# Two-layer bf16-split softmax attention with gating, a recurrence and an MLP

A Trainium2 kernel in raw Bass, and a series of changes to it. Each change is traced through the code, then its result is given.

For each batch the kernel runs an attention stage with gated outputs, a recurrence with an MLP, and a second attention stage, with every engine following its own instruction stream and semaphores ordering them. Queries and keys are split into three bf16 parts, stored to DRAM and reloaded as 96 product rows of `q6` and `k6`; three further rows of `q6` hold the split negated row maximum, against rows of 1.0 in `k6`. The tensor engine fills a ring of three PSUM banks with score tiles, the vector engine reduces them to `pmax`, and `split_max` turns each chunk's maxima into `mparts`. One ring element per chunk transposes `mparts` into a ring bank, the vector engine copies it to `mrow`, and the sync engine loads it into `q6`. `scores`, the exponentials and `products` then run per key tile, with values passing through the four slots of `v_ring`.

## The inputs

The reference program's inputs, by name, type and shape:

~~~text
L0_attn_x: float32 [4, 2048, 256]
L0_attn_Wk: float32 [256, 256]
L0_attn_Wv: float32 [256, 256]
L0_attn_Wr: float32 [256, 256]
L0_attn_Wo: float32 [256, 256]
L0_attn_time_decay: float32 [256]
L0_attn_time_first: float32 [256]
L0_attn_mixer_scale: float32 [256]
L0_attn_Wfc: float32 [1024, 256]
L0_attn_Wmlp: float32 [256, 1024]
L0_attn_mlp_scale: float32 [256]
L0_ffn_Wq: float32 [256, 256]
L0_ffn_bq: float32 [256]
L0_ffn_Wk: float32 [256, 256]
L0_ffn_bk: float32 [256]
L0_ffn_Wv: float32 [256, 256]
L0_ffn_bv: float32 [256]
L0_ffn_Wp: float32 [256, 256]
L0_ffn_bp: float32 [256]
L0_ffn_Wr: float32 [15, 256]
L0_ffn_br: float32 [15]
L0_ffn_Ws: float32 [2, 256]
L0_ffn_bs: float32 [2]
L0_ffn_temperature: float32 [16, 1, 1]
L0_ffn_query_embedding: float32 [16, 1, 16]
~~~

## The kernel

This version passes the check below. Parts that the changes do not touch are left out, as marked.

~~~python
from contextlib import ExitStack
import concourse.bass as bass
from concourse import mybir
F32 = mybir.dt.float32
BF16 = mybir.dt.bfloat16
ACT = mybir.ActivationFunctionType
ALU = mybir.AluOpType
AX = mybir.AxisListType
P = 128
D = 256
KIN = D // P
H, HD = 16, 16
HPG = 4
HG = H // HPG
CH = 512
TPC = CH // P
HID = 1024
HT = HID // P
NGATE, NSH = 15, 2
TOPK = 3
LN_EPS, RMS_EPS = 1e-5, 1e-6
LEAD = 3
Q_PART = (0, 0, 1, 0, 2, 1)
K_PART = (0, 1, 0, 2, 0, 1)
NPROD = len(Q_PART)
ROWS = NPROD * HD
AUG = ROWS + 3
VSLOTS = 4
E_BANK, O_BANK, M_BANK = 0, 4, 5
M_BANKS = 3
class Steps:
    def __init__(self, sem, per_batch):
        self.sem, self.per_batch, self.n = sem, per_batch, 0
    def did(self, ins):
        ins.then_inc(self.sem, 1)
        self.n += 1
        return self.n
    def wait(self, eng, b, n=None):
        eng.wait_ge(self.sem, b * self.per_batch + (self.n if n is None else n))
def build(nc, io, B, S, totals):
    C = S // CH
    KT = S // P
    U = KT
    NC = HG * C
    assert S % CH == 0 and U > LEAD and NC > 2
    RING_PRO = 4 * (U + LEAD) + 1
    RING_BODY = 4 * U + 1
    RING_STAGE = RING_PRO + (NC - 1) * RING_BODY
    MT_PRO, MT_BODY = 4 * U + 3, 4 * (U - LEAD) + 3
    counts = {}
    with ExitStack() as ctx:
        def sb(name, shape, dt=F32):
            return ctx.enter_context(nc.sbuf_tensor(name, shape, dt))
        def sem(name):
            return ctx.enter_context(nc.semaphore(name))
        ident = sb("ident", [P, P])
        ident_bf = sb("ident_bf", [P, P], BF16)
        wq, wk, wv = (sb(n, [P, KIN, D]) for n in ("wq", "wk", "wv"))
        NOUT = D + NGATE + NSH
# ... lines 60 to 66 left out
        bk = sb("bk", [P, KIN])
        temp = sb("temp", [P, 4, H])
        mixs, mlps = sb("mixs", [P, D]), sb("mlps", [P, D])
        decay = sb("decay", [P, 2, KIN])
        mhalf = sb("mhalf", [P, 2 * H])
        x_res = sb("x_res", [P, KT, D])
        bn = sb("bn", [P, KT, 6])
        mv = sb("mv", [P, KT, 2])
        rstd = sb("rstd", [P, KT])
        msq = sb("msq", [P, KT])
        k6 = sb("k6", [P, 2 * HPG * S], BF16)
        v_ring = sb("v_ring", [P, VSLOTS, HPG, 2 * HD])
        pmax = sb("pmax", [P, HPG * TPC * C])
        negm = sb("negm", [P, 2, HPG * TPC])
        mparts = sb("mparts", [P, 3 * HPG * TPC], BF16)
        mrow = sb("mrow", [3 * HPG * TPC, P], BF16)
        rden = sb("rden", [P, KT, H])
        rnorm = sb("rnorm", [P, 2, 2, 2 * H])
        NG = NGATE + NSH
        lg = sb("lg", [P, KT, NG])
        gsm = sb("gsm", [P, 8, KT])
        sw = sb("sw", [P, KT, NSH])
        top = sb("top", [P, KT, 8])
        R = HT * CH
        work = sb("work", [P, 6 * R])
        assert KT * D <= R and HPG * S <= 2 * R
        def region(first, words=KT * D):
            return work[:, first * R:first * R + words]
        q6 = region(0, HPG * S).bitcast(BF16)
        o_t = region(2, HG * S)
        prob = region(4, 2 * HPG * CH).rearrange("p (s h q) -> p s h q", s=2, h=HPG)
        v_all = region(5).rearrange("p (t d) -> p t d", d=D)
        xn_t = region(2).rearrange("p (k t) -> p k t", k=KIN)
# ... lines 100 to 114 left out
        x1 = region(5).rearrange("p (t d) -> p t d", d=D)
        ksb = sb("ksb", [P, 2, CH])
        st = sb("st", [P, 2, KIN, CH + 1])
        hid = region(3, 2 * R).rearrange("p (a h t) -> p a h t", a=2, h=HT)
        z_relu = ksb
        ps = ctx.enter_context(nc.psum_tensor("ps", [P, 8, CH], F32))
        k_scr = nc.dram_tensor("k_scr", [3, D, S], BF16, kind="Internal").ap()
        q_scr = nc.dram_tensor("q_scr", [3, D, S], BF16, kind="Internal").ap()
# ... lines 123 to 140 left out
        v_slot, pv_done, o_copied = sem("v_slot"), sem("pv_done"), sem("o_copied")
        max_ready, max_free, m_step = sem("max_ready"), sem("max_free"), sem("m_step")
        mrow_ready, mrow_in = sem("mrow_ready"), sem("mrow_in")
        on_ps, hn_ready, ht_ps, ht_sb, y_ps, y_read = (
# ... lines 145 to 157 left out
        NCONST = 24
        def waited(eng):
            eng.nop(nofuse=True)
        @block.sync
        def _(sp):
            def tiles(w, n):
                return w.rearrange("(k p) n -> p k n", k=n)
# ... lines 165 to 182 left out
            ]:
                sp.dma_start(dst, src).then_inc(consts_in, 16)
            def load_operands(s, hg):
                half = (hg % 2) * HPG * S
                for r in range(NPROD):
                    for op, scr, part in ((k6, k_scr, K_PART[r]), (q6, q_scr, Q_PART[r])):
                        sp.dma_start(
                            op[HD * r:HD * r + HD, half:half + HPG * S].rearrange("d (h t) -> d h t", h=HPG),
                            scr[part, hg * HPG * HD:(hg + 1) * HPG * HD, :].rearrange("(h d) t -> d h t", h=HPG),
                        ).then_inc(ops_loaded, 16)
            def ffn(s):
                for c in range(C):
                    for kt in range(KIN):
                        sp.wait_ge(k_parts, s * KIN * C + KIN * c + kt + 1)
                        sp.dma_start(k_scr[:, kt * P:(kt + 1) * P, c * CH:(c + 1) * CH].rearrange("r p t -> p r t"),
                                     kst[:, kt, :, :]).then_inc(k_stored[kt], 16)
                    for kt in range(KIN):
                        sp.wait_ge(q_parts, s * KIN * C + KIN * c + kt + 1)
                        sp.dma_start(q_scr[:, kt * P:(kt + 1) * P, c * CH:(c + 1) * CH].rearrange("r p t -> p r t"),
                                     qst[:, kt, :, :]).then_inc(q_stored[kt], 16)
                for stored in (*k_stored, *q_stored):
                    sp.wait_ge(stored, (s + 1) * 16 * C)
                load_operands(s, 0)
                sp.wait_ge(ops_loaded, 32 * NPROD * (s * HG + 1))
                load_operands(s, 1)
                def load_mrow(ch):
                    sp.wait_ge(mrow_ready, s * NC + ch + 1)
                    at = ((ch // C) % 2) * (HPG * S) + (ch % C) * CH
                    for r in range(3):
                        for h in range(HPG):
                            sp.dma_start(q6[ROWS + r:ROWS + r + 1, bass.ds(at + h * S, CH)]
                                         .rearrange("o (x q) -> o x q", q=P),
                                         mrow[(r * HPG + h) * TPC:(r * HPG + h + 1) * TPC, :]).then_inc(mrow_in, 16)
                load_mrow(0)
                for hg in range(HG):
                    with sp.Fori(0, C if hg < HG - 1 else C - 1) as c:
                        load_mrow(hg * C + c + 1)
                    if hg + 2 < HG:
                        sp.wait_ge(qk_ready, 2 * U * (s * NC + (hg + 1) * C))
                        sp.wait_ge(ops_loaded, 32 * NPROD * (s * HG + hg + 2))
                        load_operands(s, hg + 2)
            with sp.Fori(0, B) as b:
                xb = io["x"][bass.ds(b, 1), :, :].rearrange("o (t p) d -> p (o t) d", p=P)
                ob = io["out"][bass.ds(b, 1), :, :].rearrange("o (t p) d -> p (o t) d", p=P)
                for c in range(C):
                    sp.wait_ge(x_out[c], b * 16)
                    sp.dma_start(x_res[:, c * TPC:(c + 1) * TPC, :], xb[:, c * TPC:(c + 1) * TPC, :])\
                      .then_inc(x_in[c], 16)
                for layer in range(2):
                    ffn(b * 2 + layer)
                for c in range(C):
                    sp.wait_ge(x_final, b * C + c + 1)
                    sp.dma_start(ob[:, c * TPC:(c + 1) * TPC, :], x_res[:, c * TPC:(c + 1) * TPC, :])\
                      .then_inc(x_out[c], 16)
            for c in range(C):
                sp.wait_ge(x_out[c], B * 16)
        @block.gpsimd
        def _(gp):
# ... lines 241 to 243 left out
            gp.wait_ge(pool_setup, 2)
            gp.memset(k6[ROWS:AUG, :], 1.0).then_inc(pool_setup, 1)
            gp.wait_ge(pool_setup, 3)
            gp.wait_ge(setup_done, 1)
            def inv_sqrt(b, out, src, mul, add, n):
                pool.did(gp.tensor_scalar(out, src, mul, add, ALU.mult, ALU.add))
                pool.wait(gp, b)
                return gp.tensor_tensor(out, out, mhalf[:, 0:n], ALU.pow)
            def ffn(b, s):
                gp.wait_ge(var_ready, s + 1)
                waited(gp)
                inv_sqrt(b, rstd[:, :], mv[:, :, 1], 1.0, LN_EPS, KT).then_inc(rstd_ready, 1)
                for c in range(C):
                    for a in range(2):
                        gp.wait_ge(q_sq, s * 2 * C + 2 * c + a + 1)
                        pool.did(gp.tensor_tensor(rnorm[:, a, 1, :], rnorm[:, a, 0, :], mhalf[:, :], ALU.pow))
                        pool.wait(gp, b)
                        gp.tensor_tensor(rnorm[:, a, 0, :].rearrange("p (t h) -> p t h", h=H),
                                         rnorm[:, a, 1, :].rearrange("p (t h) -> p t h", h=H),
                                         temp[:, 0:1, :].broadcast_to([P, 2, H]), ALU.mult).then_inc(q_rn, 1)
                    for a in range(KIN):
                        gp.wait_ge(k_read, s * KIN * C + KIN * c + a + 1)
                        pool.did(gp.tensor_tensor(kf[:, a, :], kf[:, a, :], kst[:, a, 0, :], ALU.subtract))
                        pool.wait(gp, b)
                        waited(gp)
                        pool.did(gp.tensor_copy(kst[:, a, 1, :], kf[:, a, :]))
                        pool.wait(gp, b)
                        gp.tensor_tensor(kst[:, a, 2, :], kf[:, a, :], kst[:, a, 1, :], ALU.subtract)\
                          .then_inc(k_parts, 1)
                gp.wait_ge(xn_ready, (s + 1) * C)
                gp.tensor_tensor(x_res[:, :, :], x_res[:, :, :],
                                 bp[:, :].unsqueeze(1).broadcast_to([P, KT, D]), ALU.add).then_inc(bp_added, 1)
                gp.wait_ge(v_read, (s + 1) * 2 * C)
                waited(gp)
                def v_slots(ch, g0):
                    group = gp.snap((ch // C) * (HPG * HD)) if not isinstance(ch, int) else (ch // C) * HPG * HD
                    for u in range(U):
                        gp.wait_ge(pv_done, g0 + u + 1)
                        waited(gp)
                        gp.tensor_copy(v_ring[:, u % VSLOTS, :, 0:HD],
                                       v_all[:, u, bass.ds(group, HPG * HD)]
                                       .rearrange("p (h d) -> p h d", h=HPG)).then_inc(v_slot, 1)
                with gp.Fori(0, NC) as i:
                    v_slots(i, (s * NC + i) * U)
            with gp.Fori(0, B) as b:
                pool.n = 0
                ffn(b, b * 2)
                gp.wait_ge(a_var, b + 1)
                waited(gp)
                inv_sqrt(b, rstd[:, :], mv[:, :, 1], 1.0, LN_EPS, KT).then_inc(a_rstd, 1)
                gp.wait_ge(sq_done, b * KT + KT)
                waited(gp)
                inv_sqrt(b, msq[:, :], msq[:, :], 1.0 / D, RMS_EPS, KT).then_inc(rms_ready, 1)
                for c in range(C):
                    for kt in range(KIN):
                        gp.wait_ge(r_exp, b * KIN * C + KIN * c + kt + 1)
                        waited(gp)
                        r = rt[:, kt, c * CH:(c + 1) * CH]
                        gp.tensor_scalar(r, r, 1.0, None, ALU.add).then_inc(r_den, 1)
                gp.wait_ge(sq2_done, b * KT + KT)
                waited(gp)
                inv_sqrt(b, msq[:, :], msq[:, :], 1.0 / D, RMS_EPS, KT).then_inc(rms2_ready, 1)
                ffn(b, b * 2 + 1)
            counts["pool"] = pool.n
        @block.scalar
        def _(act):
            act.wait_ge(setup_step, 2)
# ... lines 311 to 318 left out
            def transposed(b_c, ps_sem, sb_sem, dst, c):
                for kt in range(KIN):
                    act.wait_ge(ps_sem, b_c * KIN + kt + 1)
                    act.copy(dst[:, kt, c * CH:(c + 1) * CH], ps[:, kt, :]).then_inc(sb_sem, 1)
            def ffn(b, s):
                def parts(c, bank, kind_ps, n0, f, stage, stored, bias, done):
                    for a in range(KIN):
                        act.wait_ge(kind_ps, n0 + a + 1)
                        if c >= 1:
                            act.wait_ge(stored[a], (s * C + c) * 16)
                        act.activation(f[:, a, :], ps[:, bank + a, :], ACT.Identity,
                                       bias=bias[:, a:a + 1] if bias is not None else 0.0)
                        act.activation(stage[:, a, 0, :], ps[:, bank + a, :], ACT.Identity,
                                       bias=bias[:, a:a + 1] if bias is not None else 0.0).then_inc(done, 1)
                transposed(s * C, xt_ps, xt_sb, xn_t, 0)
                for c in range(C):
                    n0 = s * KIN * C + KIN * c
                    parts(c, 4, k_ps, n0, kf, kst, k_stored, bk, k_read)
                    if c + 1 < C:
                        transposed(s * C + c + 1, xt_ps, xt_sb, xn_t, c + 1)
                    parts(c, 0, qt_ps, n0, qf, qst, q_stored, None, qt_read)
                def chunk(i):
                    n = s * NC + i
                    for u in range(U):
                        for half in range(2):
                            act.wait_ge(qk_ready, 2 * (n * U + u) + half + 1)
                            if half == 0:
                                act.wait_ge(pv_done, n * U + u - 1 + VSLOTS)
                            act.activation(prob[:, u % 2, 2 * half:2 * half + 2, :],
                                           ps[:, E_BANK + 2 * half:E_BANK + 2 * half + 2, :], ACT.Exp)\
                               .then_inc(exp_done, 1)
                    act.wait_ge(pv_done, n * U + U + VSLOTS)
                    act.copy(o_t[:, bass.ds(i * CH, CH)], ps[:, O_BANK, :]).then_inc(o_copied, 1)
                with act.Fori(0, NC) as i:
                    chunk(i)
                for t in range(KT):
                    if t % 2 == 0:
                        p = t // 2
                        act.wait_ge(ht_ps, s * (KT // 2) + p + 1)
                        act.copy(h_t[:, :, t * P:(t + 2) * P],
                                 ps[:, 2 + p % 2, :].rearrange("p (k t) -> p k t", k=KIN)).then_inc(ht_sb, 1)
                        if p == 0:
                            continue
                    for tt in ((t - 2, t - 1) if t % 2 == 0 else ()):
                        read_y(s, tt)
                for tt in (KT - 2, KT - 1):
                    read_y(s, tt)
                act.wait_ge(gate_in, s + 1)
                act.activation(lg[:, :, :], lg[:, :, :], ACT.Exp).then_inc(gate_exp, 1)
            def read_y(s, t):
                act.wait_ge(y_ps, s * KT + t + 1)
                act.copy(y[:, t, :], ps[:, 4 + t % 4, 0:D])
                act.copy(lg[:, t, :], ps[:, 4 + t % 4, D:NOUT]).then_inc(y_read, 1)
# ... lines 372 to 397 left out
                def square(n):
                    c, j = divmod(n, HT)
                    act.wait_ge(fc_read, b * HT * C + n + 1)
                    if c >= 2:
                        act.wait_ge(out_ps, b * 2 * C + 2 * (c - 1))
                    act.activation(hid[:, c % 2, j, :], z_relu[:, j % 2, :], ACT.Square, scale=0.5)\
                       .then_inc(hid_ready, 1)
# ... lines 405 to 418 left out
        def _(ve):
# ... lines 420 to 440 left out
            def statistics(b, src, signal, arrived=None):
                ready = []
                for t in range(KT):
                    if arrived is not None and t % TPC == 0:
                        ve.wait_ge(x_in[t // TPC], (b + 1) * 16)
                    ready.append(dve.did(ve.bn_stats(bn[:, t, :], src[:, t, :])))
                for t in range(KT):
                    dve.wait(ve, b, ready[t])
                    waited(ve)
                    ins = ve.bn_aggr(mv[:, t, :], bn[:, t, :])
                ins.then_inc(signal, 1)
            def heads(ap, t):
                return ap.rearrange("p (t h d) -> p t h d", t=t, h=H)
            def ffn(b, s, layer):
                statistics(b, x_res, var_ready, arrived=True if layer == 0 else None)
                ve.wait_ge(rstd_ready, s + 1)
                for t in range(KT):
                    ins = ve.tensor_scalar(xn[:, t, :], x_res[:, t, :], mv[:, t, 0:1], rstd[:, t:t + 1],
                                           ALU.subtract, ALU.mult)
                    if t % TPC == TPC - 1:
                        ins.then_inc(xn_ready, 1)
                for c in range(C):
# ... lines 463 to 476 left out
                    for a in range(2):
                        n = s * 2 * C + 2 * c + a
                        ve.wait_ge(v_ps, n + 1)
                        ve.tensor_tensor(v_all[:, c * TPC + 2 * a:c * TPC + 2 * a + 2, :],
                                         ps[:, 6 + a, :].rearrange("p (t d) -> p t d", t=2),
                                         bv[:, :].unsqueeze(1).broadcast_to([P, 2, D]), ALU.add).then_inc(v_read, 1)
# ... lines 483 to 493 left out
                          .then_inc(q_done, 1)
                    for a in range(KIN):
                        ve.wait_ge(qt_read, s * KIN * C + KIN * c + a + 1)
                        k1 = dve.did(ve.tensor_tensor(qf[:, a, :], qf[:, a, :], qst[:, a, 0, :], ALU.subtract))
                        dve.wait(ve, b, k1)
                        k2 = dve.did(ve.tensor_copy(qst[:, a, 1, :], qf[:, a, :]))
                        dve.wait(ve, b, k2)
                        ve.tensor_tensor(qst[:, a, 2, :], qf[:, a, :], qst[:, a, 1, :], ALU.subtract)\
                          .then_inc(q_parts, 1)
                def elements(base, first, count, mt, chain, tile0):
                    tile = tile0
                    for e in range(count):
                        bank = M_BANK + e % M_BANKS
                        ve.wait_ge(max_ready, base + e + 1)
                        if e == mt:
                            ve.wait_ge(mrow_in, 16 * 3 * HPG * chain)
                            ve.tensor_copy(mrow[:, :], ps[0:3 * HPG * TPC, bank, 0:P // 2].bitcast(BF16))\
                              .then_inc(mrow_ready, 1)
                            ve.wait_ge(mrow_ready, chain + 1)
                            ve.sem_inc(max_free, 1)
                            continue
                        ve.tensor_reduce(pmax[:, tile:tile + 1], ps[:, bank, :], AX.X, ALU.max).then_inc(max_free, 1)
                        tile += 1
                        if tile == HPG * TPC * C:
                            split_max(chain, base + e + 1)
                            tile = 0
                def split_max(n, taken):
                    k = 5 * n
                    parts = mparts[:, :].rearrange("p (r x) -> p r x", r=3)
                    ve.wait_ge(max_free, taken)
                    ve.tensor_reduce(negm[:, 0, :], pmax[:, :].rearrange("p (x c) -> p x c", c=C), AX.X, ALU.max,
                                     negate=True).then_inc(m_step, 1)
                    ve.wait_ge(m_step, k + 1)
                    ve.tensor_copy(parts[:, 0, :], negm[:, 0, :]).then_inc(m_step, 1)
                    ve.wait_ge(m_step, k + 2)
                    ve.tensor_tensor(negm[:, 1, :], negm[:, 0, :], parts[:, 0, :], ALU.subtract).then_inc(m_step, 1)
                    ve.wait_ge(m_step, k + 3)
                    ve.tensor_copy(parts[:, 1, :], negm[:, 1, :]).then_inc(m_step, 1)
                    ve.wait_ge(m_step, k + 4)
                    ve.tensor_tensor(parts[:, 2, :], negm[:, 1, :], parts[:, 1, :], ALU.subtract).then_inc(m_step, 1)
                    ve.wait_ge(m_step, k + 5)
                elements(s * RING_STAGE, 0, RING_PRO, MT_PRO, s * NC, 0)
                with ve.Fori(0, NC - 1) as i:
                    elements(s * RING_STAGE + RING_PRO + i * RING_BODY, 0, RING_BODY, MT_BODY, s * NC + i + 1, 4 * LEAD)
                for t in range(KT):
                    ve.wait_ge(on_ps, s * KT + t + 1)
                    o = ps[:, t % 2, :].rearrange("p (h e) -> p h e", h=H)
                    k1 = dve.did(ve.reciprocal(rden[:, t, :].unsqueeze(2), o[:, :, HD:HD + 1]))
                    dve.wait(ve, b, k1)
                    ve.tensor_tensor(hn[:, t, :].rearrange("p (h d) -> p h d", h=H), o[:, :, 0:HD],
                                     rden[:, t, :].unsqueeze(2).broadcast_to([P, H, HD]), ALU.mult)\
                      .then_inc(hn_ready, 1)
                ve.wait_ge(y_read, (s + 1) * KT)
                def link(ins):
                    dve.did(ins)
                    dve.wait(ve, b)
# ... lines 550 to 553 left out
                link(ve.tensor_reduce(col[1], shared, AX.X, ALU.max))
                link(ve.tensor_tensor(routed, routed, col[0].broadcast_to([P, KT, NGATE]), ALU.subtract))
                ve.tensor_tensor(shared, shared, col[1].broadcast_to([P, KT, NSH]), ALU.subtract).then_inc(gate_in, 1)
                ve.wait_ge(gate_exp, s + 1)
                link(ve.tensor_reduce(col[2], routed, AX.X, ALU.add))
                dve.did(ve.tensor_reduce(col[3], shared, AX.X, ALU.add))
                for t in range(KT):
                    last = ve.max(top[:, t, :], lg[:, t, 0:NGATE])
                link(last)
                link(ve.tensor_reduce(col[4], top[:, :, 0:TOPK], AX.X, ALU.add))
                link(ve.reciprocal(gsm[:, 2:4, :], gsm[:, 2:4, :]))
# ... lines 565 to 571 left out
                for t in range(KT):
                    last = ve.scalar_tensor_tensor(x_res[:, t, :], y[:, t, :], gsm[:, 7, t:t + 1], x_res[:, t, :],
                                                   ALU.mult, ALU.add)
                    if layer == 1 and t % TPC == TPC - 1:
                        last.then_inc(x_final, 1)
                if layer == 0:
                    link(last)
            def recurrence(b):
                statistics(b, x_res, a_var)
                ve.wait_ge(a_rstd, b + 1)
                for t in range(KT):
                    ve.tensor_scalar(x1[:, t, :], x_res[:, t, :], mv[:, t, 0:1], rstd[:, t:t + 1],
                                     ALU.subtract, ALU.mult).then_inc(x1_ready, 1)
                ve.wait_ge(rms_ready, b + 1)
                for t in range(KT):
                    last = ve.tensor_scalar(n1[:, t, :], x1[:, t, :], msq[:, t:t + 1], None, ALU.mult)
                    if t % TPC == TPC - 1:
                        last.then_inc(n1_ready, 1)
                def add_mix(c):
                    for a in range(2):
                        ve.wait_ge(mix_ps, b * 2 * C + 2 * c + a + 1)
                        x = x1[:, c * TPC + 2 * a:c * TPC + 2 * a + 2, :]
                        ve.tensor_tensor(x, x, ps[:, a, :].rearrange("p (t d) -> p t d", t=2), ALU.add)\
                          .then_inc(x2_ready, 1)
# ... lines 596 to 625 left out
                for t in range(KT):
                    last = ve.tensor_scalar(n1[:, t, :], x1[:, t, :], msq[:, t:t + 1], None, ALU.mult)
                    if t % TPC == TPC - 1:
                        last.then_inc(n2_ready, 1)
                for c in range(C):
                    xs = x_res[:, c * TPC:(c + 1) * TPC, :]
                    dve.did(ve.tensor_tensor(xs, xs, x1[:, c * TPC:(c + 1) * TPC, :], ALU.add))
                def add_out(c):
                    for a in range(2):
                        ve.wait_ge(out_ps, b * 2 * C + 2 * c + a + 1)
                        x = x_res[:, c * TPC + 2 * a:c * TPC + 2 * a + 2, :]
                        dve.wait(ve, b)
                        ve.tensor_tensor(x, x, ps[:, 6 + a, :].rearrange("p (t d) -> p t d", t=2), ALU.add)\
                          .then_inc(out_read, 1)
# ... lines 640 to 655 left out
        def _(pe):
            pe.wait_ge(setup_done, 1)
            def transposes(c, src, ready, ready_at, signal, banks=(0, 1)):
                pe.wait_ge(ready, ready_at)
                for kt in range(KIN):
                    for j in range(TPC):
                        last = pe.transpose(ps[:, banks[kt], j * P:(j + 1) * P],
                                            src[:, c * TPC + j, kt * P:(kt + 1) * P], ident[:, :])
                    last.then_inc(signal, 1)
            def natural(c, a, w, acts, bank, signal):
                for j in range(2):
                    t = c * TPC + 2 * a + j
                    for kt in range(KIN):
                        last = pe.matmul(ps[:, bank, j * D:(j + 1) * D], acts[:, kt, t * P:(t + 1) * P], w[:, kt, :],
                                         start=kt == 0, stop=kt == KIN - 1)
                last.then_inc(signal, 1)
            def columns(c, m, w, acts, bank):
                for kt in range(KIN):
                    last = pe.matmul(ps[:, bank, :], w[:, kt, m * P:(m + 1) * P], acts[:, kt, c * CH:(c + 1) * CH],
                                     start=kt == 0, stop=kt == KIN - 1)
                return last
            def ffn(s):
                transposes(0, xn, xn_ready, s * C + 1, xt_ps)
                for c in range(C):
# ... lines 680 to 699 left out
                    for kt in range(KIN):
                        for j in range(TPC):
                            a, t = divmod(j, 2)
                            last = pe.transpose(ps[:, kt, j * P:(j + 1) * P],
                                                qn[:, a, t * D + kt * P:t * D + (kt + 1) * P], ident[:, :])
                        last.then_inc(qt_ps, 1)
                n = (s + 1) * 2 * C
                for sm in (qt_read, k_read, v_read):
                    pe.wait_ge(sm, n)
                def offsets(ch):
                    at_k = ((ch // C) % 2) * (HPG * S)
                    at_q = at_k + (ch % C) * CH
                    return (at_k, at_q) if isinstance(ch, int) else (pe.snap(at_k), pe.snap(at_q))
                def scores(at, u, half, n):
                    pe.wait_ge(exp_done, 2 * (n * U + u) + half + 1)
                    for h in (2 * half, 2 * half + 1):
                        last = pe.matmul(ps[:, E_BANK + h, :], k6[0:AUG, bass.ds(at[0] + h * S + u * P, P)],
                                         q6[0:AUG, bass.ds(at[1] + h * S, CH)], start=True, stop=True)
                    last.then_inc(qk_ready, 1)
                def element(base, e, mt, m_at, at, tile):
                    back = e - M_BANKS + 1 if e >= M_BANKS else (-1, 0, -2)[e]
                    if not (mt == MT_PRO and e < M_BANKS):
                        pe.wait_ge(max_free, base + back)
                    bank = M_BANK + e % M_BANKS
                    if e == mt:
                        pe.wait_ge(m_step, 5 * m_at + 5)
                        waited(pe)
                        pe.transpose(ps[0:3 * HPG * TPC, bank, 0:P // 2].bitcast(BF16), mparts[:, :], ident_bf[:, :])\
                          .then_inc(max_ready, 1)
                        return
                    x, kc = divmod(tile, C)
                    h, qt = divmod(x, TPC)
                    pe.matmul(ps[:, bank, :], q6[0:ROWS, bass.ds(at[1] + h * S + qt * P, P)],
                              k6[0:ROWS, bass.ds(at[0] + h * S + kc * CH, CH)], start=True, stop=True)\
                      .then_inc(max_ready, 1)
                def products(u, n):
                    pe.wait_ge(exp_done, 2 * (n * U + u) + 4)
                    pe.wait_ge(v_slot, n * U + u + 1)
                    if u == 0:
                        pe.wait_ge(o_copied, n)
                    for h in range(HPG):
                        last = pe.matmul(ps[32 * h:32 * h + 2 * HD, O_BANK, :], v_ring[:, u % VSLOTS, h, :],
                                         prob[:, u % 2, h, :], start=u == 0, stop=u == U - 1)
                    last.then_inc(pv_done, 1)
                NT = HPG * TPC * C
                pe.wait_ge(ops_loaded, 32 * NPROD * (s * HG + 1))
                at0, at1 = offsets(0), offsets(1)
                tile = 0
                for e in range(RING_PRO):
                    first = e < NT
                    if e == NT and 1 // C > 0:
                        pe.wait_ge(ops_loaded, 32 * NPROD * (s * HG + 2))
                    element(s * RING_STAGE, e, MT_PRO, s * NC, at0 if first else at1, tile % NT)
                    tile += e != MT_PRO
                pe.wait_ge(mrow_in, 16 * 3 * HPG * (s * NC + 1))
                for half in range(2):
                    scores(at0, 0, half, s * NC)
                with pe.Fori(0, NC - 1) as i:
                    n = s * NC + i
                    here, ahead, ahead2 = offsets(i), offsets(i + 1), offsets((i + 2) % NC)
                    base = s * RING_STAGE + RING_PRO + i * RING_BODY
                    tile, e = 4 * LEAD, 0
                    for u in range(U):
                        if u == U - 1:
                            pe.wait_ge(mrow_in, 16 * 3 * HPG * (n + 2))
                        for half in range(2):
                            if u < U - 1:
                                scores(here, u + 1, half, n)
                            else:
                                scores(ahead, 0, half, n + 1)
                            for _ in range(2 + (u == U - 1 and half == 1)):
                                if tile == NT:
                                    pe.wait_ge(ops_loaded, 32 * NPROD * (s * HG + ((i + 2) % NC) // C + 1))
                                element(base, e, MT_BODY, n + 1, ahead if tile < NT else ahead2, tile % NT)
                                tile += e != MT_BODY
                                e += 1
                        products(u, n)
                n = s * NC + NC - 1
                at = offsets(NC - 1)
                for u in range(U):
                    if u < U - 1:
                        for half in range(2):
                            scores(at, u + 1, half, n)
                    products(u, n)
                pe.wait_ge(o_copied, (s + 1) * NC)
                pe.wait_ge(max_free, (s + 1) * RING_STAGE)
                def turn(t):
                    if t >= 2:
                        pe.wait_ge(hn_ready, s * KT + t - 1)
                    for hg in range(HG):
                        last = pe.transpose(ps[:, t % 2, hg * P:(hg + 1) * P], o_t[:, hg * S + t * P:hg * S + (t + 1) * P],
                                            ident[:, :])
                    last.then_inc(on_ps, 1)
                def back(p):
                    pe.wait_ge(hn_ready, s * KT + 2 * p + 2)
                    if p >= 2:
                        pe.wait_ge(ht_sb, s * (KT // 2) + p - 1)
                    for j in range(2):
                        for kt in range(KIN):
                            last = pe.transpose(ps[:, 2 + p % 2, kt * 2 * P + j * P:kt * 2 * P + (j + 1) * P],
                                                hn[:, 2 * p + j, kt * P:(kt + 1) * P], ident[:, :])
                    last.then_inc(ht_ps, 1)
                def project(t):
                    pe.wait_ge(ht_sb, s * (KT // 2) + t // 2 + 1)
                    if t >= 4:
                        pe.wait_ge(y_read, s * KT + t - 3)
                    for kt in range(KIN):
                        last = pe.matmul(ps[:, 4 + t % 4, 0:NOUT], h_t[:, kt, t * P:(t + 1) * P], wprs[:, kt, :],
                                         start=kt == 0, stop=kt == KIN - 1)
                    last.then_inc(y_ps, 1)
                turn(0)
                turn(1)
# ... lines 812 to 822 left out
            def recurrence(b):
                transposes(0, n1, n1_ready, b * C + 1, nt_ps)
                def mix(c):
                    pe.wait_ge(rw_ready, b * KIN * C + KIN * (c + 1))
                    if c + 2 < C:
                        pe.wait_ge(nt_sb, b * KIN * C + KIN * (c + 3))
                    else:
                        pe.wait_ge(nt_sb, (b + 1) * KIN * C)
                    for a in range(2):
                        if c >= 1:
                            pe.wait_ge(x2_ready, b * 2 * C + 2 * (c - 1) + a + 1)
                        natural(c, a, ao, rw, a, mix_ps)
# ... lines 835 to 853 left out
                def down(c):
                    pe.wait_ge(hid_ready, b * HT * C + HT * (c + 1))
                    for a in range(2):
                        if c >= 1:
                            pe.wait_ge(out_read, b * 2 * C + 2 * (c - 1) + a + 1)
                        for j in range(2):
                            t = 2 * a + j
                            for m in range(HT):
                                last = pe.matmul(ps[:, 6 + a, j * D:(j + 1) * D], hid[:, c % 2, m, t * P:(t + 1) * P],
                                                 wmlp[:, m, :], start=m == 0, stop=m == HT - 1)
                        last.then_inc(out_ps, 1)
                for c in range(C):
                    pe.wait_ge(mt_sb, b * KIN * C + KIN * (c + 1))
# ... lines 867 to 882 left out
def kernel(**inputs):
# ... lines 884 to 887 left out
    def arr(name):
        return np.asarray(inputs[name])
    def turned(name):
        return np.ascontiguousarray(arr(name).T)
    def columns_of(*names):
        return np.ascontiguousarray(np.stack([arr(n).reshape(2, 128).T for n in names], axis=1))
# ... lines 894 to 908 left out
    B, S, _ = host["x"].shape
    def program(totals):
        nc = bacc.Bacc("TRN2", target_bir_lowering=False, num_devices=1)
        io = {n: nc.dram_tensor(f"in_{n}", a.shape, _mybir.dt.from_np(a.dtype), kind="ExternalInput").ap()
              for n, a in host.items()}
        io["out"] = nc.dram_tensor("out_0", host["x"].shape, _mybir.dt.float32, kind="ExternalOutput").ap()
        return nc, build(nc, io, B, S, totals)
# ... lines 916 to 921 left out
~~~

## The check

Each version is built for the chip and then run in the instruction-level simulator with its race detector on. The run must end, and the outputs must be finite and agree with the reference within bounds. A version can fail by a data race (a PSUM bank conflict among them), a semaphore race, a deadlock, NaN or inf, wrong values, a read of memory that it has not written, or a refusal by the build. The simulator fills memory that was never written with NaN and refuses most reads of bytes that still belong to an earlier tile.

## Change 1, to the kernel above

~~~diff
--- before.py
+++ after.py
@@ -279,7 +279,6 @@
                     group = gp.snap((ch // C) * (HPG * HD)) if not isinstance(ch, int) else (ch // C) * HPG * HD
                     for u in range(U):
                         gp.wait_ge(pv_done, g0 + u + 1)
-                        waited(gp)
                         gp.tensor_copy(v_ring[:, u % VSLOTS, :, 0:HD],
                                        v_all[:, u, bass.ds(group, HPG * HD)]
                                        .rearrange("p (h d) -> p h d", h=HPG)).then_inc(v_slot, 1)
@@ -289,10 +288,8 @@
                 pool.n = 0
                 ffn(b, b * 2)
                 gp.wait_ge(a_var, b + 1)
-                waited(gp)
                 inv_sqrt(b, rstd[:, :], mv[:, :, 1], 1.0, LN_EPS, KT).then_inc(a_rstd, 1)
                 gp.wait_ge(sq_done, b * KT + KT)
-                waited(gp)
                 inv_sqrt(b, msq[:, :], msq[:, :], 1.0 / D, RMS_EPS, KT).then_inc(rms_ready, 1)
                 for c in range(C):
                     for kt in range(KIN):
~~~

The change deletes the `waited(gp)` no-op after the `pv_done` wait in `v_slots` and the ones after the `a_var` and `sq_done` waits. Two things are to be checked: whether each `gp.tensor_copy` into `v_ring` is still ordered after the `products` that read its slot, and whether each `inv_sqrt` is still ordered after the writes to `mv` and `msq` and earlier reads of `rstd`.

`waited` is `eng.nop(nofuse=True)`, with no `then_inc` and no wait of its own. `gp.wait_ge(pv_done, g0 + u + 1)` still stands before the copy on the same queue, the form already printed at `gp.wait_ge(q_sq, ...)`, where a `tensor_tensor` follows directly. `products` raises `pv_done` on its last matmul, and matmuls complete in program order. Scalar's end-of-chunk threshold, `n * U + U + VSLOTS`, puts the count four ahead of the products. With G = g0 + u, the wait for G + 1 means products 0 to G - 4 have finished. U is 4C, so the slot is G % 4 and its previous reader is product G - 4: the order holds.

`statistics` raises `a_var` on the `bn_aggr` for the last t, at the end of a strict FIFO queue, and Pool still waits for b + 1. The stage's `xn` reads of `rstd` are covered earlier, by Pool's own `gp.wait_ge(xn_ready, (s + 1) * C)`. The `sq_done` wait still demands all KT counts of the batch before `msq` is touched. Inside `inv_sqrt`, `pool.wait` separates the two instructions. Every dependency keeps its wait.

Verdict: it passes the check.

Result: the version passed the check.

## Change 2, to the kernel above

~~~diff
--- before.py
+++ after.py
@@ -79,7 +79,7 @@
         pmax = sb("pmax", [P, HPG * TPC * C])
         negm = sb("negm", [P, 2, HPG * TPC])
         mparts = sb("mparts", [P, 3 * HPG * TPC], BF16)
-        mrow = sb("mrow", [3 * HPG * TPC, P], BF16)
+        mrow = sb("mrow", [3 * HPG, CH], BF16)
         rden = sb("rden", [P, KT, H])
         rnorm = sb("rnorm", [P, 2, 2, 2 * H])
         NG = NGATE + NSH
@@ -207,12 +207,9 @@
                 load_operands(s, 1)
                 def load_mrow(ch):
                     sp.wait_ge(mrow_ready, s * NC + ch + 1)
-                    at = ((ch // C) % 2) * (HPG * S) + (ch % C) * CH
-                    for r in range(3):
-                        for h in range(HPG):
-                            sp.dma_start(q6[ROWS + r:ROWS + r + 1, bass.ds(at + h * S, CH)]
-                                         .rearrange("o (x q) -> o x q", q=P),
-                                         mrow[(r * HPG + h) * TPC:(r * HPG + h + 1) * TPC, :]).then_inc(mrow_in, 16)
+                    rows = q6[ROWS:AUG, :].rearrange("r (g t) -> r g t", t=S)
+                    sp.dma_start(rows[:, bass.ds(((ch // C) % 2) * HPG, HPG), bass.ds((ch % C) * CH, CH)],
+                                 mrow[:, :]).then_inc(mrow_in, 16)
                 load_mrow(0)
                 for hg in range(HG):
                     with sp.Fori(0, C if hg < HG - 1 else C - 1) as c:
@@ -506,8 +503,8 @@
                         bank = M_BANK + e % M_BANKS
                         ve.wait_ge(max_ready, base + e + 1)
                         if e == mt:
-                            ve.wait_ge(mrow_in, 16 * 3 * HPG * chain)
-                            ve.tensor_copy(mrow[:, :], ps[0:3 * HPG * TPC, bank, 0:P // 2].bitcast(BF16))\
+                            ve.wait_ge(mrow_in, 16 * chain)
+                            ve.tensor_copy(mrow[:, :], ps[0:3 * HPG, bank, 0:CH // 2].bitcast(BF16))\
                               .then_inc(mrow_ready, 1)
                             ve.wait_ge(mrow_ready, chain + 1)
                             ve.sem_inc(max_free, 1)
@@ -519,18 +516,19 @@
                             tile = 0
                 def split_max(n, taken):
                     k = 5 * n
-                    parts = mparts[:, :].rearrange("p (r x) -> p r x", r=3)
+                    parts = mparts[:, :].rearrange("p (q r h) -> p r h q", r=3, h=HPG)
+                    neg = [negm[:, j, :].rearrange("p (h q) -> p h q", h=HPG) for j in range(2)]
                     ve.wait_ge(max_free, taken)
                     ve.tensor_reduce(negm[:, 0, :], pmax[:, :].rearrange("p (x c) -> p x c", c=C), AX.X, ALU.max,
                                      negate=True).then_inc(m_step, 1)
                     ve.wait_ge(m_step, k + 1)
-                    ve.tensor_copy(parts[:, 0, :], negm[:, 0, :]).then_inc(m_step, 1)
+                    ve.tensor_copy(parts[:, 0, :, :], neg[0]).then_inc(m_step, 1)
                     ve.wait_ge(m_step, k + 2)
-                    ve.tensor_tensor(negm[:, 1, :], negm[:, 0, :], parts[:, 0, :], ALU.subtract).then_inc(m_step, 1)
+                    ve.tensor_tensor(neg[1], neg[0], parts[:, 0, :, :], ALU.subtract).then_inc(m_step, 1)
                     ve.wait_ge(m_step, k + 3)
-                    ve.tensor_copy(parts[:, 1, :], negm[:, 1, :]).then_inc(m_step, 1)
+                    ve.tensor_copy(parts[:, 1, :, :], neg[1]).then_inc(m_step, 1)
                     ve.wait_ge(m_step, k + 4)
-                    ve.tensor_tensor(parts[:, 2, :], negm[:, 1, :], parts[:, 1, :], ALU.subtract).then_inc(m_step, 1)
+                    ve.tensor_tensor(parts[:, 2, :, :], neg[1], parts[:, 1, :, :], ALU.subtract).then_inc(m_step, 1)
                     ve.wait_ge(m_step, k + 5)
                 elements(s * RING_STAGE, 0, RING_PRO, MT_PRO, s * NC, 0)
                 with ve.Fori(0, NC - 1) as i:
@@ -751,7 +749,7 @@
                         pe.wait_ge(ops_loaded, 32 * NPROD * (s * HG + 2))
                     element(s * RING_STAGE, e, MT_PRO, s * NC, at0 if first else at1, tile % NT)
                     tile += e != MT_PRO
-                pe.wait_ge(mrow_in, 16 * 3 * HPG * (s * NC + 1))
+                pe.wait_ge(mrow_in, 16 * (s * NC + 1))
                 for half in range(2):
                     scores(at0, 0, half, s * NC)
                 with pe.Fori(0, NC - 1) as i:
@@ -761,7 +759,7 @@
                     tile, e = 4 * LEAD, 0
                     for u in range(U):
                         if u == U - 1:
-                            pe.wait_ge(mrow_in, 16 * 3 * HPG * (n + 2))
+                            pe.wait_ge(mrow_in, 16 * (n + 2))
                         for half in range(2):
                             if u < U - 1:
                                 scores(here, u + 1, half, n)
~~~

The change reshapes `mrow` to twelve rows of `CH`, loads it into `q6` with one DMA, reorders `mparts`, and rescales the `mrow_in` waits. Two things are to be checked: whether the transpose in `element` writes the `ps` rows and columns that the copy into `mrow` reads, and whether the `load_mrow` DMA places each row of `mrow` at its part and head in `q6`.

The transpose in `element` is untouched: it writes `ps[0:3 * HPG * TPC, bank, 0:P // 2]`, 48 rows of 64 words, or 128 bf16 columns. The new copy reads `ps[0:3 * HPG, bank, 0:CH // 2]`, 12 rows of 256 words. Words 64 to 255 of those rows, 12 x 192 = 2304, are not written by the transpose. The prologue's `MT_PRO` is 4U + 3, so the bank was last filled by element 4U, whose matmul wrote fp32 scores over `ps[:, bank, :]`. This transpose leaves bytes it does not address as they were.

Read as bf16, each stale word yields its high half and its low 16 mantissa bits. A low half whose bits 14 to 7 are all ones is NaN unless bits 6 to 0 are zero, about one pattern in 256, so some nine among 2304.

The `load_mrow` DMA itself is consistent: row 4r + h of `mrow` goes to part r, head h, in element order. Query tiles 1 to 3, however, lie in PSUM rows 12 to 47, which the copy never reads. The copy precedes `mrow_ready`, so the NaN is met there, on reading `ps`.

Verdict: it produces NaN or inf.

Result: the version produced NaN or inf.

~~~text
NonfiniteError: ps has 12 nan elements, 0.1953125%
~~~

## Change 3, to the kernel above

~~~diff
--- before.py
+++ after.py
@@ -751,7 +751,7 @@
                         pe.wait_ge(ops_loaded, 32 * NPROD * (s * HG + 2))
                     element(s * RING_STAGE, e, MT_PRO, s * NC, at0 if first else at1, tile % NT)
                     tile += e != MT_PRO
-                pe.wait_ge(mrow_in, 16 * 3 * HPG * (s * NC + 1))
+                pe.wait_ge(mrow_in, 16 * (s * NC + 1))
                 for half in range(2):
                     scores(at0, 0, half, s * NC)
                 with pe.Fori(0, NC - 1) as i:
~~~

The change lowers the `mrow_in` threshold that `pe` waits for before the first `scores` of a stage to `16 * (s * NC + 1)`. Two things are to be checked: whether that threshold implies that every `load_mrow(0)` DMA of stage `s` has landed in `q6`, and whether it agrees with the units of the other `mrow_in` waits in `elements` and the `pe` loop.

`load_mrow` still issues 3 x HPG = 12 DMAs per chunk, each with `.then_inc(mrow_in, 16)`, back to back and with no wait between them. One chunk is therefore worth 192. In stage 0 the edited line asks for 16 * (0 + 1) = 16, one twelfth of that. The Trainium skill's page on DMA bandwidth and descriptors says that completion on an issuing queue is not FIFO, and that transfers in flight on one semaphore fill each other's counts. Any of the twelve can supply the 16, so the passing of the wait identifies no transfer. `scores(at0, 0, half, s * NC)` follows and reads `q6[0:AUG, ...]`: rows 96 to 98 for four heads, the destinations of all twelve. PE has no other printed wait on these loads before it. This wait is a semaphore race, and the read behind it is unordered.

The other waits keep the old unit: `16 * 3 * HPG * chain` in `elements` and `16 * 3 * HPG * (n + 2)` in the loop, which first applies to chunk 1. In stage 1 the edited threshold is 16 * (NC + 1), below the 192 * NC that stage 0 left, so there it holds nothing back.

Verdict: it fails with a semaphore race.

Result: the version failed with a semaphore race.

~~~text
SemaphoreRace: PE (I-12270) waits for semaphore $147 mrow_in >= 16, which can be met by SP (I-207) (incremented it to 16) and also by SP (I-214) (incremented it to 128): on hardware the wait may pass after either.
~~~

## Change 4, to the kernel above

~~~diff
--- before.py
+++ after.py
@@ -724,8 +724,10 @@
                     if e == mt:
                         pe.wait_ge(m_step, 5 * m_at + 5)
                         waited(pe)
-                        pe.transpose(ps[0:3 * HPG * TPC, bank, 0:P // 2].bitcast(BF16), mparts[:, :], ident_bf[:, :])\
-                          .then_inc(max_ready, 1)
+                        for x in range(TPC):
+                            last = pe.transpose(ps[0:3 * HPG, bank, x * P // 2:(x + 1) * P // 2].bitcast(BF16),
+                                                mparts[:, x * 3 * HPG:(x + 1) * 3 * HPG], ident_bf[:, :])
+                        last.then_inc(max_ready, 1)
                         return
                     x, kc = divmod(tile, C)
                     h, qt = divmod(x, TPC)
~~~

The change replaces the single transpose of `mparts` in `element` with `TPC` transposes of `3 * HPG` columns each, side by side in one bank. Two things are to be checked: whether the copy into `mrow` reads only `ps` rows and columns that these transposes write, and whether each slice of `3 * HPG` columns holds the parts and heads that `mrow` and `load_mrow` expect.

The copy is unchanged: it reads `ps[0:3 * HPG * TPC, bank, 0:P // 2]`, 48 rows of 64 words. The four new transposes write `ps[0:3 * HPG, bank, ...]`, 12 rows, at words 0 to 255. Only the block x = 0 falls inside the copy's window. Rows 12 to 47, 36 x 64 = 2304 words, still hold what the bank's previous element left: in the prologue that is element 4U, three before `MT_PRO`, whose matmul filled `ps[:, bank, :]` with fp32 scores.

The copy takes those words as bf16 pairs. The low half of a score is arbitrary mantissa bits, and when its eight exponent positions are all ones it reads as NaN or infinity; at one in 256, about nine of 2304 do. The vector engine therefore reads NaN from `ps` at its first `e == mt`.

The slices are a second fault. `mparts` is still ordered `(r x)`, with 16 columns per part, so slice 1, columns 12 to 23, mixes head 3 of part 0 with heads 0 and 1 of part 1. `mrow` wants those as rows 12 to 23, but they lie in words 64 to 127, which nothing copies. The copy comes before `load_mrow`, so the stale read is met first.

Verdict: it produces NaN or inf.

Result: the version produced NaN or inf.

~~~text
NonfiniteError: ps has 11 nan elements, 0.17903645833333331%
~~~
